# Filler matmuls that keep the tensor engine's clock up during the prologue, with the ScalarE, VectorE and TensorE prologue steps reordered

A Trainium2 kernel in raw Bass, reviewed for correctness before it was run.

## The reference

~~~python
import numpy as np
import jax
import jax.numpy as jnp
def _softmax(x, axis=-1):
    return jax.nn.softmax(x, axis=axis)
def _gelu(x):
    return jax.nn.gelu(x, approximate=True)
def _silu(x):
    return jax.nn.silu(x)
def _sigmoid(x):
    return jax.nn.sigmoid(x)
def _layernorm(x, axis=-1, eps=1e-05):
    m = jnp.mean(x, axis=axis, keepdims=True)
    v = jnp.var(x, axis=axis, keepdims=True)
    return (x - m) / jnp.sqrt(v + eps)
def _scatter_add(tgt, idx, src, axis=0):
    return tgt.at[idx].add(src)
def _segment_sum(src, seg, n):
    return jax.ops.segment_sum(src, seg, n)
kernel_name = 'mk_vit_tower_d1_tok_img256_r4_719273'
def setup_inputs(seed: int=0):
    np.random.seed(seed)
    _w = jnp.asarray
    def _rec_inputs():
        import jax
        import jax.numpy as jnp
        _rk = jax.random.key(seed)
        x = -7.10856e-05 + 0.999911 * jax.random.normal(jax.random.fold_in(_rk, 1), (64, 1, 84, 84), jnp.float32)
        return x
    x = _rec_inputs()
    def _L0_tok_setup():
        import jax, jax.numpy as jnp
        import numpy as np
        INV_SQRT2 = 0.7071067811865476
        def haar_dwt2(x):
            lo = (x[..., ::2] + x[..., 1::2]) * INV_SQRT2
            hi = (x[..., ::2] - x[..., 1::2]) * INV_SQRT2
            cA = (lo[..., ::2, :] + lo[..., 1::2, :]) * INV_SQRT2
            cH = (lo[..., ::2, :] - lo[..., 1::2, :]) * INV_SQRT2
            cV = (hi[..., ::2, :] + hi[..., 1::2, :]) * INV_SQRT2
            cD = (hi[..., ::2, :] - hi[..., 1::2, :]) * INV_SQRT2
            return (cA, (cH, cV, cD))
        def wavedec2_maps(x, levels):
            a = x
            details = []
            for _ in range(levels):
                a, d = haar_dwt2(a)
                details.append(d)
            maps = [a]
            for d in reversed(details):
                maps.extend(d)
            return maps
        key = jax.random.key(seed)
        k1, k2 = jax.random.split(key)
        B, H, W_img = (64, 256, 256)
        x = jax.random.normal(k1, (B, 1, H, W_img), dtype=jnp.float32)
        n_maps = 1 + 3 * 2
        W = jax.random.normal(k2, (n_maps, 64), dtype=jnp.float32) * (1.0 / np.sqrt(n_maps))
        b = jnp.zeros((64,), dtype=jnp.float32)
        return {'x': x, 'W': W, 'b': b}
    _L0_tok_all = _L0_tok_setup()
    _L0_tok_in = {k: v for k, v in _L0_tok_all.items() if k in ('W', 'b')}
    del _L0_tok_all
    def _L0_attn_setup():
        import jax, jax.numpy as jnp
        import numpy as np
        from math import sqrt
        DIM = 64
        key = jax.random.key(seed)
        k1, k2, k3, k4 = jax.random.split(key, 4)
        B, T, D, H, R = (2, 1024, DIM, 8, 32)
        def xavier(k, shape, fan_in, fan_out):
            a = sqrt(6.0 / (fan_in + fan_out))
            return jax.random.uniform(k, shape, jnp.float32, -a, a)
        x = jax.random.normal(k1, (B, T, D), jnp.float32)
        Q = xavier(k2, (H, R, D), D, R)
        K = xavier(k3, (H, R, D), D, R)
        VO = xavier(k4, (H, D, D), D, D)
        return {'x': x, 'Q': Q, 'K': K, 'VO': VO}
    _L0_attn_all = _L0_attn_setup()
    _L0_attn_in = {k: v for k, v in _L0_attn_all.items() if k in ('Q', 'K', 'VO')}
    del _L0_attn_all
    def _L0_ffn_setup():
        import jax, jax.numpy as jnp
        import numpy as np
        E = 8
        K = 2
        D = 64
        H = 128
        DOUT = 64
        EPS = 1e-05
        key = jax.random.key(seed)
        ks = jax.random.split(key, 9)
        s = 0.02
        return {'x': jax.random.normal(ks[0], (4, 2048, D), jnp.float32), 'gamma': 1.0 + 0.05 * jax.random.normal(ks[1], (D,), jnp.float32), 'beta': 0.05 * jax.random.normal(ks[2], (D,), jnp.float32), 'Wr': 0.01 * jax.random.normal(ks[3], (D, E), jnp.float32), 'br': jnp.zeros((E,), jnp.float32), 'W1': s * jax.random.normal(ks[4], (E, D, H), jnp.float32), 'b1': s * jax.random.normal(ks[5], (E, H), jnp.float32), 'W2': s * jax.random.normal(ks[6], (E, H, DOUT), jnp.float32), 'b2': s * jax.random.normal(ks[7], (E, DOUT), jnp.float32)}
    _L0_ffn_all = _L0_ffn_setup()
    _L0_ffn_in = {k: v for k, v in _L0_ffn_all.items() if k in ('gamma', 'beta', 'Wr', 'br', 'W1', 'b1', 'W2', 'b2')}
    del _L0_ffn_all
    return {'x': x, 'L0_tok_W': _L0_tok_in['W'], 'L0_tok_b': _L0_tok_in['b'], 'L0_attn_Q': _L0_attn_in['Q'], 'L0_attn_K': _L0_attn_in['K'], 'L0_attn_VO': _L0_attn_in['VO'], 'L0_ffn_gamma': _L0_ffn_in['gamma'], 'L0_ffn_beta': _L0_ffn_in['beta'], 'L0_ffn_Wr': _L0_ffn_in['Wr'], 'L0_ffn_br': _L0_ffn_in['br'], 'L0_ffn_W1': _L0_ffn_in['W1'], 'L0_ffn_b1': _L0_ffn_in['b1'], 'L0_ffn_W2': _L0_ffn_in['W2'], 'L0_ffn_b2': _L0_ffn_in['b2']}
def reference(x, L0_tok_W, L0_tok_b, L0_attn_Q, L0_attn_K, L0_attn_VO, L0_ffn_gamma, L0_ffn_beta, L0_ffn_Wr, L0_ffn_br, L0_ffn_W1, L0_ffn_b1, L0_ffn_W2, L0_ffn_b2):
    import jax
    import jax.numpy as jnp
    def _L0_tok_ref(x, W, b):
        import jax, jax.numpy as jnp
        import numpy as np
        INV_SQRT2 = 0.7071067811865476
        def haar_dwt2(x):
            lo = (x[..., ::2] + x[..., 1::2]) * INV_SQRT2
            hi = (x[..., ::2] - x[..., 1::2]) * INV_SQRT2
            cA = (lo[..., ::2, :] + lo[..., 1::2, :]) * INV_SQRT2
            cH = (lo[..., ::2, :] - lo[..., 1::2, :]) * INV_SQRT2
            cV = (hi[..., ::2, :] + hi[..., 1::2, :]) * INV_SQRT2
            cD = (hi[..., ::2, :] - hi[..., 1::2, :]) * INV_SQRT2
            return (cA, (cH, cV, cD))
        def wavedec2_maps(x, levels):
            a = x
            details = []
            for _ in range(levels):
                a, d = haar_dwt2(a)
                details.append(d)
            maps = [a]
            for d in reversed(details):
                maps.extend(d)
            return maps
        imgs = x[:, 0]
        B = imgs.shape[0]
        maps = wavedec2_maps(imgs, 2)
        proc = [jax.image.resize(m, (B, 8, 8), method='bilinear') for m in maps]
        feat = jnp.stack(proc, axis=1)
        feat = feat.reshape(B, feat.shape[1], 64).transpose(0, 2, 1)
        return feat @ W + b
    def _L0_attn_ref(x, Q, K, VO):
        import jax, jax.numpy as jnp
        import numpy as np
        from math import sqrt
        DIM = 64
        d = x.shape[-1]
        q = jnp.einsum('btd,hrd->bhtr', x, Q)
        k = jnp.einsum('bud,hrd->bhur', x, K)
        scores = jnp.einsum('bhtr,bhur->bhtu', q, k) / sqrt(d)
        attn = jax.nn.softmax(scores, axis=-1)
        ctx = jnp.einsum('bhtu,bud->bhtd', attn, x)
        out = jnp.einsum('bhtd,hde->bte', ctx, VO)
        return out
    def _L0_ffn_ref(x, gamma, beta, Wr, br, W1, b1, W2, b2):
        import jax, jax.numpy as jnp
        import numpy as np
        E = 8
        K = 2
        D = 64
        H = 128
        DOUT = 64
        EPS = 1e-05
        mu = jnp.mean(x, axis=-1, keepdims=True)
        var = jnp.mean(jnp.square(x - mu), axis=-1, keepdims=True)
        xn = (x - mu) * jax.lax.rsqrt(var + EPS) * gamma + beta
        logits = jnp.einsum('bsd,de->bse', xn, Wr) + br
        top_vals, top_idx = jax.lax.top_k(logits, K)
        w = jax.nn.softmax(top_vals, axis=-1)
        w_full = jnp.einsum('bsk,bske->bse', w, jax.nn.one_hot(top_idx, E, dtype=w.dtype))
        y = jnp.zeros(x.shape[:-1] + (DOUT,), x.dtype)
        for e in range(E):
            h = jax.nn.gelu(jnp.einsum('bsd,dh->bsh', xn, W1[e]) + b1[e], approximate=False)
            y_e = jnp.einsum('bsh,hd->bsd', h, W2[e]) + b2[e]
            y = y + y_e * w_full[..., e, None]
        return y
    h = _L0_tok_ref(x, L0_tok_W, L0_tok_b)
    h = h + _L0_attn_ref(_layernorm(h, axis=-1), L0_attn_Q, L0_attn_K, L0_attn_VO)
    h = h + _L0_ffn_ref(_layernorm(h, axis=-1), L0_ffn_gamma, L0_ffn_beta, L0_ffn_Wr, L0_ffn_br, L0_ffn_W1, L0_ffn_b1, L0_ffn_W2, L0_ffn_b2)
    return h
_drawn_inputs = setup_inputs
def setup_inputs(seed=0):
    import zlib
    import numpy as np
    out = dict(_drawn_inputs(seed))
    spreads = {'L0_tok_b': (0.0, 0.1), 'L0_ffn_br': (0.0, 0.539)}
    factors = {'L0_ffn_gamma': 8.0,
     'L0_ffn_beta': 8.0,
     'L0_ffn_Wr': 8.0,
     'L0_ffn_W1': 7.383,
     'L0_ffn_b1': 29.426,
     'L0_ffn_W2': 6.804,
     'L0_ffn_b2': 32.579}
    for name, (base, spread) in spreads.items():
        noise = np.random.default_rng([zlib.crc32(name.encode()), seed]).standard_normal(out[name].shape)
        drawn = base * np.exp(spread * noise) if base else spread * noise
        out[name] = jnp.asarray(drawn.astype(out[name].dtype))
    for name, factor in factors.items():
        out[name] = (out[name] * factor).astype(out[name].dtype)
    return out
~~~

## The kernel before

This version passed the check below.

Parts that the change does not touch are left out, as marked.

~~~python
import concourse.bass as bass
from concourse import mybir
from contextlib import ExitStack
F32 = mybir.dt.float32
F32R = mybir.dt.float32r
BF16 = mybir.dt.bfloat16
ALU = mybir.AluOpType
ACT = mybir.ActivationFunctionType
AX = mybir.AxisListType
IMGS, PX, T, D = 64, 84, 64, 64
GRID = 8
HEADS, R = 8, 32
EXPERTS, HID = 8, 128
HALVES, PAIRS = 2, 16
NPAIR = HALVES * PAIRS
GP = 4
GCOL = GP * 2 * T
NG = NPAIR // GP
TOK = IMGS * T
MAPS = 7
FROWS = 64
QCOL = 512
NQ = TOK // (2 * QCOL)
EPS = 1e-5
BIG = -3.0e38
MAGIC = 0x5F3759DF
I32 = mybir.dt.int32
X_BANKS = (0, 1, 2, 3, 5, 6, 7, 5)
def vit_block(nc, x, tok_w, tok_b, wq, wk, wvo, gamma, beta, wr, br, w1, b1, w2, b2,
              ops_c, square_c, pick_c, out):
    ctx = ExitStack()
    with ctx:
        def sb(name, shape, dt=F32):
            return ctx.enter_context(nc.sbuf_tensor(name, shape, dt))
        def sem(name):
            return ctx.enter_context(nc.semaphore(name))
        early = sb("early", [128, IMGS * 2 * PX])
        img = early[0:PX // 2, :].rearrange("r (b s w) -> r b s w", b=IMGS, s=2)
        hid = early[:, 0:4 * QCOL].rearrange("p (b c) -> p b c", b=4)
        hw = early[:, 4 * QCOL:8 * QCOL].rearrange("p (b c) -> p b c", b=4)
        yT = early[:, 8 * QCOL:9 * QCOL]
        gq = early[:, 9 * QCOL:17 * QCOL].rearrange("p (b q t) -> p b q t", b=2, q=4)
        xd = early[:, 17 * QCOL:19 * QCOL].rearrange("p (b t) -> p b t", b=2)
        pn = early[:, 19 * QCOL:21 * QCOL].rearrange("p (b t) -> p b t", b=2)
        ops = sb("ops", [PX, 8 * GRID + 4 * FROWS])
        rowop = ops[0:PX // 2, 0:8 * GRID].rearrange("r (s k) -> r s k", s=2)
        colop = ops[:, 8 * GRID:].rearrange("w (r k) -> w r k", r=4)
        t0 = sb("t0", [128, PAIRS, PX])
        t1 = sb("t1", [PX, 16, PAIRS, GRID])
        feat = sb("feat", [128, 2 * PAIRS * GRID])
        square = sb("square", [128, 2 * 128 + 2 * GRID + 1])
        ident = square[:, 0:128]
        fold_f = square[:, 128:256]
        mask = square[:, 256:256 + GRID]
        rev = square[:, 256 + GRID:256 + 2 * GRID]
        one = square[:, 256 + 2 * GRID:]
        wrep = sb("wrep", [128, D])
        wavg = sb("wavg", [128, 1])
        wtok = sb("wtok", [128, GRID, D])
        wmean = sb("wmean", [128, GRID])
        identb = sb("identb", [128, 128], BF16)
        fold = sb("fold", [128, 128], F32R)
        pick_f = sb("pick_f", [24, EXPERTS, 128])
        pick = sb("pick", [24, EXPERTS, 128], BF16)
        h = sb("h", [128, NQ, 2, 4, D])
        xc = sb("xc", [128, NQ, 2, 4, D])
        sq = sb("sq", [128, NQ, 2, 4, D])
        x12 = sb("x12", [128, 8 * NQ, 2, D])
        xT = sb("xT", [128, TOK], F32R)
        xfT = sb("xfT", [128, TOK], F32R)
        mean = sb("mean", [128, 8 * NQ])
        var = sb("var", [128, 8 * NQ])
        hvar = sb("hvar", [128, 8 * NQ])
        rstd = sb("rstd", [128, 8 * NQ])
        tmp = sb("tmp", [128, 8 * NQ])
        gam = sb("gam", [128, 1])
        bet = sb("bet", [128, 1])
        q_s = sb("q_s", [R, HEADS, D])
        k_s = sb("k_s", [R, HEADS, 2, D])
        qk1 = sb("qk1", [128, HEADS * D], F32R)
        qk2 = sb("qk2", [128, HEADS * D], F32R)
        vo = sb("vo", [128, 4, D])
        sc = sb("sc", [128, 2, 512])
        ex = sb("ex", [128, 2, 512])
        pT = sb("pT", [128, 2, 512])
        vv = sb("vv", [128, 2, 2, 4, D])
        mx = sb("mx", [128, 2, HEADS])
# ... lines 88 to 98 left out
        b2p = sb("b2p", [24, 3, D], BF16)
        wr_s = sb("wr_s", [128, EXPERTS])
        wrab = sb("wrab", [128, 2 * EXPERTS], F32R)
        br_s = sb("br_s", [128, EXPERTS])
        brf = sb("brf", [128, EXPERTS])
        lg = sb("lg", [128, 16, EXPERTS])
        lg2 = sb("lg2", [128, 16, EXPERTS])
        oh1 = sb("oh1", [128, 16, EXPERTS])
        oh2 = sb("oh2", [128, 16, EXPERTS])
        ca = sb("ca", [128, 16, EXPERTS])
        top1 = sb("top1", [128, 16])
        top2 = sb("top2", [128, 16])
        at = sb("at", [128, 16])
        lead = sb("lead", [128, 2, 16])
        g1 = sb("g1", [128, 16])
        g2 = sb("g2", [128, 16])
        gp = sb("gp", [128, 16, 3, EXPERTS], BF16)
        gT = sb("gT", [24, TOK], BF16)
        gTs = sb("gTs", [24, 2 * QCOL], BF16)
        banks = ctx.enter_context(nc.psum_tensor("banks", [128, 8, 512], F32))
        ps = [banks[:, b, :] for b in range(8)]
        VPB, TB, OB, SIDE = ps[4], ps[5], ps[6], ps[7]
        YB = ps[6]
        ld_x = [sem(f"ld_x{c}") for c in range(4)]
        ld_row, ld_con, ld_tok, ld_att, ld_ffn, ld_ffp = (sem(n) for n in ("ld_row", "ld_con", "ld_tok", "ld_att", "ld_ffn", "ld_ffp"))
        zeroed, consts, wtok_sb, wprep, bias_mm, bias_sb = (sem(n) for n in ("zeroed", "consts", "wtok_sb", "wprep", "bias_mm", "bias_sb"))
        t0_mm, t0_act, t0_dve, t1_mm, t1_act, t1_dve = (sem(n) for n in ("t0_mm", "t0_act", "t0_dve", "t1_mm", "t1_act", "t1_dve"))
        ft_mm, ft_sb, mean_mm, h_mm, h_sb = (sem(n) for n in ("ft_mm", "ft_sb", "mean_mm", "h_mm", "h_sb"))
        qk_mm, qk_half, qk_sb = sem("qk_mm"), sem("qk_half"), sem("qk_sb")
        dve_step = sem("dve_step")
        centred, squared, normed, part1, part2 = (sem(n) for n in ("centred", "squared", "normed", "part1", "part2"))
        xt_mm, xt_act, xt_dve = sem("xt_mm"), sem("xt_act"), sem("xt_dve")
        x_mm, x_sb, prep_mm, prep_sb = sem("x_mm"), sem("x_sb"), sem("prep_mm"), sem("prep_sb")
        s_mm, mx_done, s_sub, e_done, sm_done, r_done, p_norm = (sem(n) for n in (
            "s_mm", "mx_done", "s_sub", "e_done", "sm_done", "r_done", "p_norm"))
        t_mm, t_sb, v_mm, v_sb, o_mm, o_sb = (sem(n) for n in ("t_mm", "t_sb", "v_mm", "v_sb", "o_mm", "o_sb"))
        side_mm, side_free = sem("side_mm"), sem("side_free")
        join_mm, join_sb, mean_sb, lg_sb, pool_step = (sem(n) for n in ("join_mm", "join_sb", "mean_sb", "lg_sb", "pool_step"))
        rstd_sb, gates_mm, gates_sb = sem("rstd_sb"), sem("gates_mm"), sem("gates_sb")
        lead_v, lead_t, gate_sp = sem("lead_v"), sem("lead_t"), sem("gate_sp")
        gts_sb, u_mm, g_mm, hid_sb, hw_sb, y_mm, y_sb, yt_mm, h_out, stored = (sem(n) for n in (
            "gts_sb", "u_mm", "g_mm", "hid_sb", "hw_sb", "y_mm", "y_sb", "yt_mm", "h_out", "stored"))
        block = ctx.enter_context(nc.Block())
        def halfs(t, f):
            return t[:, 2 * f:2 * f + 2].rearrange("p k a j e -> p (k a j) e")
        def centre(engine, f):
            c = slice(16 * f, 16 * f + 16)
            return engine.tensor_tensor(halfs(xc, f), halfs(h, f), mean[:, c].unsqueeze(2).to_broadcast([128, 16, D]), ALU.subtract)
        def apply(engine, f):
            c = slice(16 * f, 16 * f + 16)
            return engine.tensor_tensor(halfs(sq, f), halfs(xc, f), rstd[:, c].unsqueeze(2).to_broadcast([128, 16, D]), ALU.mult)
        def second_part(engine, f):
            c = slice(16 * f, 16 * f + 16)
            return engine.tensor_tensor(x12[:, c, 1, :], halfs(sq, f), x12[:, c, 0, :], ALU.subtract)
        def gates(engine, link, f):
            up = lambda ap: ap.unsqueeze(2).to_broadcast([128, 16, EXPERTS])
            engine.wait_ge(lead_t, f + 1)
            engine.tensor_scalar(g1[:, :], lead[:, 1, :], 0.5, 0.5, ALU.mult, ALU.add)
# ... lines 157 to 202 left out
        def _(pool):
            pool.memset(wrep[:, :], 0.0).then_inc(zeroed, 1)
            pool.wait_ge(zeroed, 1)
            for f in range(HALVES):
                pool.dma_start(wrep[64 * f:64 * f + MAPS * GRID, :], tok_w.unsqueeze(1).to_broadcast([MAPS, GRID, D])).then_inc(ld_tok, 16)
                pool.dma_start(wrep[64 * f + MAPS * GRID:64 * f + MAPS * GRID + 1, :], tok_b.rearrange("(a e) -> a e", a=1)).then_inc(ld_tok, 16)
            for f in range(2):
# ... lines 210 to 212 left out
                pool.dma_start(wr_s[c, :], wr).then_inc(ld_ffp, 16)
            pool.dma_start(br_s[:, :], br.rearrange("(a e) -> a e", a=1).to_broadcast([128, EXPERTS])).then_inc(ld_ffp, 16)
            for c in range(3):
                pool.dma_start(b2_s[8 * c:8 * c + 8, :], b2).then_inc(ld_ffp, 16)
# ... lines 217 to 233 left out
            def norm(n, b):
                pool.wait_ge(r_done, n + 1)
                pool.tensor_tensor(
                    pn[:, b, :].rearrange("p (q o u) -> p o q u", o=2, u=T),
                    ex[:, b, :].rearrange("p (o q u) -> p o q u", o=2, u=T),
                    rs[:, b, :].rearrange("p (o q) -> p o q", o=2).unsqueeze(3).to_broadcast([128, 2, 4, T]),
                    ALU.mult).then_inc(p_norm, 1)
            norm(0, 0)
# ... lines 242 to 254 left out
        def _(act):
# ... lines 256 to 271 left out
            def residual(f):
                for a in range(2):
# ... lines 274 to 276 left out
                    act.activation(h[:, 2 * f:2 * f + 2, a, :, :], ps[2 + 2 * f + a][:, :].rearrange("p (q j e) -> p q j e", q=2, e=D),
                                   ACT.Copy).then_inc(h_sb, 1)
            def squares(f, count):
                act.wait_ge(centred, count)
                act.activation(halfs(sq, f), halfs(xc, f), ACT.Square).then_inc(squared, 1)
            def first_part(f, count):
                act.wait_ge(normed, count)
                act.activation(x12[:, 16 * f:16 * f + 16, 0, :].bitcast(F32R), halfs(sq, f), ACT.Copy).then_inc(part1, 1)
            def xt_out(c):
                act.wait_ge(xt_mm, c + 1)
                f, q, a = c // 4, (c // 2) % 2, c % 2
                act.activation(
                    xT[:, :].rearrange("p (f m a j i) -> p f a j m i", f=2, m=PAIRS, a=2, i=GRID)[:, f, a, 4 * q:4 * q + 4],
                    ps[X_BANKS[c]][:, :].rearrange("p (j m i) -> p j m i", j=4, i=GRID), ACT.Copy).then_inc(xt_act, 1)
            squares(0, 2)
            residual(1)
            residual(0)
            squares(1, 3)
            first_part(0, 1)
            xt_out(1)
            xt_out(3)
            def x_twice(g, gb):
                act.wait_ge(x_mm, g + 1)
                act.activation(xd[:, gb, :], SIDE[:, :], ACT.Copy).then_inc(x_sb, 1)
            def prep(k, gb, q, bank=VPB):
                act.wait_ge(prep_mm, k + 1)
                act.activation(gq[:, gb, q, :], bank[:, :], ACT.Copy).then_inc(prep_sb, 1)
            def exps(n, b):
                act.wait_ge(s_sub, n + 1)
                act.activation(ex[:, b, :], sc[:, b, :], ACT.Exp).then_inc(e_done, 1)
            def values(n, b):
                act.wait_ge(v_mm, n + 1)
                act.activation(vv[:, b].rearrange("p a q e -> p (a q e)"), VPB[:, :], ACT.Copy).then_inc(v_sb, 1)
            x_twice(0, 0)
            for k in range(6):
                prep(k, k // 4, k % 4, (VPB, ps[2])[k % 2])
            first_part(1, 2)
            exps(0, 0)
            values(0, 0)
            exps(1, 1)
            xt_out(5)
            xt_out(7)
            @on(act)
            def slot(g, gb, p, n, left):
                act.wait_ge(t_mm, n + 1)
                act.activation(pT[:, p % 2, :], TB[:, :], ACT.Copy).then_inc(t_sb, 1)
                if p == 0 and left >= 1:
                    x_twice(g + 1, 1 - gb)
                if p < GP - 1 or left >= 1:
                    values(n + 1, (p + 1) % 2)
                if p < 2 and left >= 1:
                    prep(n + 6, 1 - gb, p + 2)
                if p >= 2 and left >= 2:
                    prep(n + 6, gb, p - 2)
                if p < 2 or left >= 1:
                    exps(n + 2, p % 2)
                if p == GP - 1:
                    act.wait_ge(o_mm, g + 1)
                    act.activation(
                        oT[:, :].rearrange("p (j c) -> p j c", j=GRID)[:, :, bass.ds(g * (GP * GRID), GP * GRID)].rearrange("p j (m i) -> p j m i", i=GRID),
                        OB[:, 0:GP * T].rearrange("p (m j i) -> p j m i", m=GP, j=GRID), ACT.Copy).then_inc(o_sb, 1)
            def input_out(f, c):
                act.wait_ge(side_mm, 6 * f + 1 + c)
                act.activation(xfT[:, f * 2048 + c * 512:f * 2048 + c * 512 + 512], SIDE[:, :], ACT.Copy).then_inc(side_free, 1)
            def lead_out(f):
                act.wait_ge(lead_v, f + 1)
                act.activation(lead[:, 1, :], lead[:, 0, :], ACT.Tanh, scale=0.5).then_inc(lead_t, 1)
# ... lines 344 to 346 left out
            def side(f, step):
                if step == (3, 1)[f]:
                    squares(f, 4 + f)
                if step == (6, 5)[f]:
                    first_part(f, 3 + f)
                first = (8, 7)[f]
                if first <= step < first + 4:
# ... lines 354 to 370 left out
        def _(dve):
# ... lines 372 to 374 left out
                ins.then_inc(dve_step, 1)
                dve.wait_ge(dve_step, steps[0])
            def rsqrt(y, v, half_v, t, first, last):
                if first == 0:
                    dve.tensor_scalar(half_v, v, -0.5, None, ALU.mult)
                    link(dve.tensor_scalar(y.bitcast(I32), v.bitcast(I32), 1, None, ALU.logical_shift_right))
                    link(dve.tensor_scalar(y.bitcast(I32), y.bitcast(I32), -1.0, float(MAGIC), ALU.mult, ALU.add))
                for _ in range(first, last):
                    link(dve.tensor_tensor(t, y, y, ALU.mult))
                    link(dve.tensor_tensor(t, t, half_v, ALU.mult))
                    link(dve.scalar_tensor_tensor(y, t, 1.5, y, op0=ALU.add, op1=ALU.mult))
            def weights(part):
                if part == 0:
                    dve.wait_ge(ld_ffn, 16 * 4)
                    dve.wait_ge(ld_ffp, 16 * 11)
                    link(dve.tensor_scalar(w1a[:, :], w1_s[:, :], gam[:, :], None, ALU.mult))
                    dve.scalar_tensor_tensor(w1b[:, :], w1_s[:, :], gam[:, :], w1a[:, :].bitcast(F32),
                                             op0=ALU.mult, op1=ALU.subtract).then_inc(wprep, 1)
                    link(dve.tensor_scalar(wrab[:, 0:EXPERTS], wr_s[:, :], gam[:, :], None, ALU.mult))
                    dve.scalar_tensor_tensor(wrab[:, EXPERTS:2 * EXPERTS], wr_s[:, :], gam[:, :], wrab[:, 0:EXPERTS].bitcast(F32),
                                             op0=ALU.mult, op1=ALU.subtract).then_inc(wprep, 1)
                if part == 1:
                    dve.wait_ge(bias_mm, 1)
                    dve.tensor_tensor(b1f[:, :], b1_s[:, :], ps[7][:, 128:136], ALU.add).then_inc(bias_sb, 1)
                    dve.tensor_tensor(brf[:, :], br_s[:, :], ps[7][:, 136:144], ALU.add).then_inc(bias_sb, 1)
            dve.wait_ge(ld_con, 16)
            dve.tensor_copy(identb[:, :], ident[:, :]).then_inc(consts, 1)
            dve.tensor_copy(fold[:, :], fold_f[:, :]).then_inc(consts, 1)
            dve.wait_ge(ld_tok, 64)
            link(dve.reduce_sum(wavg[:, :], wrep[:, :], axis=AX.X))
            link(dve.tensor_scalar(wavg[:, :], wavg[:, :], 1.0 / D, None, ALU.mult))
            dve.tensor_scalar(wmean[:, :], mask[:, :], wavg[:, :], None, ALU.mult).then_inc(wtok_sb, 1)
            dve.tensor_tensor(wtok[:, :, :], wrep[:, :].unsqueeze(1).to_broadcast([128, GRID, D]),
                              mask[:, :].unsqueeze(2).to_broadcast([128, GRID, D]), ALU.mult).then_inc(wtok_sb, 1)
            for c in (0, 2):
                dve.wait_ge(t0_mm, c + 1)
                dve.tensor_copy(t0[:, 4 * c:4 * c + 4, :].rearrange("p m w -> p (m w)"), ps[c][:, 0:4 * PX]).then_inc(t0_dve, 1)
            for c in (0, 2):
                dve.wait_ge(t1_mm, c + 1)
                dve.tensor_copy(t1[:, :, 4 * c:4 * c + 4, :].rearrange("w r m i -> w m r i"),
                                ps[4 + c][0:PX, :].rearrange("w (m r i) -> w m r i", m=4, i=GRID)).then_inc(t1_dve, 1)
            weights(0)
            dve.wait_ge(ft_mm, 1)
            dve.tensor_scalar(feat[:, :], ps[0][:, 0:256], one[:, :], None, ALU.add).then_inc(ft_sb, 1)
            dve.wait_ge(qk_half, 1)
            dve.scalar_tensor_tensor(qk2[:, :], ps[1][:, :], 1.0 / 8.0, qk1[:, :].bitcast(F32),
                                     op0=ALU.mult, op1=ALU.subtract).then_inc(qk_sb, 1)
            dve.wait_ge(mean_mm, 1)
            link(dve.tensor_copy(mean[:, :].rearrange("p (f q a j) -> p f q a j", f=2, q=2, a=2)[:, 0],
                                 ps[0][:, 0:16].rearrange("p (a q j) -> p q a j", a=2, q=2)))
            link(dve.tensor_copy(mean[:, :].rearrange("p (f q a j) -> p f q a j", f=2, q=2, a=2)[:, 1],
                                 ps[6][:, 0:16].rearrange("p (a q j) -> p q a j", a=2, q=2)))
            dve.sem_inc(mean_sb, 1)
            for a in range(2):
                    dve.wait_ge(h_mm, a + 1)
                    for q in range(2):
                        k = q
                        ins = dve.tensor_tensor(
                            xc[:, k, a, :, :], ps[2 + a][:, 256 * q:256 * q + 256].rearrange("p (j e) -> p j e", j=4),
                            mean[:, 8 * k + 4 * a:8 * k + 4 * a + 4].unsqueeze(2).to_broadcast([128, 4, D]), ALU.subtract)
                    ins.then_inc(centred, 1)
            def scale(f, count, one_eps, eps):
                c = slice(16 * f, 16 * f + 16)
                dve.wait_ge(squared, count)
                link(dve.reduce_sum(var[:, c], halfs(sq, f), axis=AX.X))
                link(dve.tensor_scalar(var[:, c], var[:, c], one_eps / D, eps, ALU.mult, ALU.add))
            def newton(f, first=0, last=3):
                c = slice(16 * f, 16 * f + 16)
                rsqrt(rstd[:, c], var[:, c], hvar[:, c], tmp[:, c], first, last)
            def xt_out(c):
                dve.wait_ge(xt_mm, c + 1)
                f, q, a = c // 4, (c // 2) % 2, c % 2
                dve.tensor_copy(
                    xT[:, :].rearrange("p (f m a j i) -> p f a j m i", f=2, m=PAIRS, a=2, i=GRID)[:, f, a, 4 * q:4 * q + 4],
                    ps[X_BANKS[c]][:, :].rearrange("p (j m i) -> p j m i", j=4, i=GRID)).then_inc(xt_dve, 1)
            scale(0, 1, 1.0, EPS)
            newton(0)
            apply(dve, 0).then_inc(normed, 1)
            scale(1, 2, 1.0, EPS)
            dve.wait_ge(part1, 1)
            second_part(dve, 0).then_inc(part2, 1)
            weights(1)
            xt_out(0)
            xt_out(2)
            newton(1)
            apply(dve, 1).then_inc(normed, 1)
            def less_max(n, b):
                dve.wait_ge(s_mm, n + 1)
                raw = banks[:, 2 * b:2 * b + 2, 0:256].rearrange("p o (q u) -> p o q u", u=T)
                peak = mx[:, b, :].rearrange("p (o q) -> p o q", o=2)
                dve.reduce_max(peak, raw, axis=AX.X).then_inc(mx_done, 1)
                dve.wait_ge(mx_done, n + 1)
                dve.tensor_tensor(sc[:, b, :].rearrange("p (o q u) -> p o q u", o=2, u=T), raw,
                                  peak.unsqueeze(3).to_broadcast([128, 2, 4, T]), ALU.subtract).then_inc(s_sub, 1)
            def sums(n, b):
                dve.wait_ge(e_done, n + 1)
                dve.reduce_sum(sm[:, b, :], ex[:, b, :].rearrange("p (h u) -> p h u", u=T), axis=AX.X).then_inc(sm_done, 1)
                dve.wait_ge(sm_done, n + 1)
                dve.reciprocal(rs[:, b, :], sm[:, b, :]).then_inc(r_done, 1)
            less_max(0, 0)
            dve.wait_ge(part1, 2)
            second_part(dve, 1).then_inc(part2, 1)
            sums(0, 0)
            less_max(1, 1)
            xt_out(4)
            xt_out(6)
            @on(dve)
            def slot(g, gb, p, n, left):
                if p < GP - 1 or left >= 1:
                    sums(n + 1, (p + 1) % 2)
                if p < 2 or left >= 1:
                    less_max(n + 2, p % 2)
            def first_largest(src, onehot, top):
                up = lambda ap: ap.unsqueeze(2).to_broadcast([128, 16, EXPERTS])
                link(dve.reduce_max(top[:, :], src[:, :, :], axis=AX.X))
                link(dve.tensor_tensor(onehot[:, :, :], src[:, :, :], up(top[:, :]), ALU.is_equal))
                link(dve.tensor_tensor(ca[:, :, :], onehot[:, :, :], rev[:, :].unsqueeze(1).to_broadcast([128, 16, EXPERTS]), ALU.mult))
                link(dve.reduce_max(at[:, :], ca[:, :, :], axis=AX.X))
                link(dve.tensor_tensor(onehot[:, :, :], ca[:, :, :], up(at[:, :]), ALU.is_equal))
            def join(f, q):
                k = 2 * f + q
                bank = SIDE if f == 0 else ps[4 + q]
                dve.wait_ge(join_mm, k + 1)
                hk = h[:, k].rearrange("p a j e -> p j a e")
                dve.tensor_tensor(hk, hk, bank[:, :].rearrange("p (j a e) -> p j a e", j=4, e=D), ALU.add).then_inc(join_sb, 1)
            def means(f):
                c = slice(16 * f, 16 * f + 16)
                dve.wait_ge(join_sb, 2 * f + 2)
                link(dve.reduce_sum(mean[:, c], halfs(h, f), axis=AX.X))
                dve.tensor_scalar(mean[:, c], mean[:, c], 1.0 / D, None, ALU.mult).then_inc(mean_sb, 1)
            def gates_out(f):
                dve.wait_ge(gates_mm, f + 1)
                dve.tensor_copy(gT[:, f * 2048 + 1024:f * 2048 + 2048], YB[0:24, :].bitcast(BF16)).then_inc(gates_sb, 1)
            def side(f, step):
# ... lines 509 to 529 left out
                if step == (12, 11)[f]:
                    dve.wait_ge(side_mm, 6 * f + 5)
                    E3 = [128, 16, EXPERTS]
                    two = SIDE[:, 0:256].rearrange("p (s c n) -> p s c n", c=2, n=EXPERTS)
                    link(dve.tensor_tensor(lg[:, :, :], two[:, :, 0, :], brf[:, :].unsqueeze(1).to_broadcast(E3), ALU.add))
                    dve.tensor_tensor(lg[:, :, :], lg[:, :, :], two[:, :, 1, :], ALU.add).then_inc(lg_sb, 1)
                    dve.wait_ge(lg_sb, f + 1)
# ... lines 537 to 557 left out
                    dve.wait_ge(y_mm, k * 8)
                    if isinstance(k, int):
                        dve.wait_ge(gates_sb, 1)
                dve.tensor_copy(gTs[:, :], gT[:, bass.ds(k * (2 * QCOL), 2 * QCOL)]).then_inc(gts_sb, 1)
                if isinstance(k, int) and k == 0:
                    means(1)
                for n in range(EXPERTS):
                    for a in range(2):
                        b = 2 * (n % 2) + a
                        dve.wait_ge(hid_sb, k * 16 + (2 * n + a + 1))
                        dve.wait_ge(g_mm, k * 16 + (2 * n + a + 1))
                        if n >= 2:
                            dve.wait_ge(y_mm, k * 8 + (n - 1))
                        dve.tensor_tensor(hw[:, b, :], hid[:, b, :], ps[4 + a][:, :], ALU.mult).then_inc(hw_sb, 1)
                    if n == 0 and not (isinstance(k, int) and k == 0):
                        result(k - 1, k)
                    side(n)
            def second_gates():
                gates_out(1)
                dve.wait_ge(side_free, 10)
                dve.wait_ge(gates_sb, 2)
            feed_forward(step, side, second_gates)
            result(NQ - 1, NQ)
        @block.tensor
        def _(pe):
            pe.wait_ge(ld_row, 16)
            for c in range(4):
                pe.wait_ge(ld_x[c], 32)
                for r in range(2):
                    for q in range(4):
                        b = 32 * (q // 2) + 8 * c + q % 2
                        last = pe.matmul(banks[32 * q:32 * q + 32, c, 0:4 * PX], rowop[:, r, :], img[:, b:b + 7:2, r, :],
                                         start=r == 0, stop=r == 1)
                last.then_inc(t0_mm, 1)
            pe.wait_ge(ld_con, 16)
            for c in range(4):
                pe.wait_ge((t0_dve, t0_act)[c % 2], c // 2 + 1)
                for m in range(4):
                    last = pe.transpose(ps[4 + c][0:PX, 128 * m:128 * m + 128], t0[:, 4 * c + m, :], ident[:, :])
                last.then_inc(t1_mm, 1)
            pe.wait_ge(t1_act, 2)
            pe.wait_ge(t1_dve, 2)
            tv = t1[:, :, :, :].rearrange("w (f a r) m i -> w f a r (m i)", f=2, a=2)
            for r in range(4):
                for f in range(HALVES):
                    last = pe.matmul(ps[0][64 * f:64 * f + 64, 0:256], colop[:, r, :], tv[:, f, :, r, :], start=r == 0, stop=r == 3)
            last.then_inc(ft_mm, 1)
            pe.wait_ge(ld_att, 80)
            for hd in range(HEADS):
                last = pe.matmul(ps[1][:, hd * D:(hd + 1) * D], k_s[:, hd, :, :], q_s[:, hd, :], start=True, stop=True)
            last.then_inc(qk_mm, 1)
            pe.wait_ge(ft_sb, 1)
            pe.wait_ge(wtok_sb, 2)
            for m in range(4):
                f, a = m // 2, m % 2
                last = pe.matmul(ps[6 * f][:, 8 * a:8 * a + 8], feat[64 * f:64 * f + 64, 128 * a:128 * a + 128],
                                 wmean[64 * f:64 * f + 64, :], start=True, stop=True)
            last.then_inc(mean_mm, 1)
            for m in range(4):
                f, a = m // 2, m % 2
                pe.matmul(ps[2 + m][:, :], feat[64 * f:64 * f + 64, 128 * a:128 * a + 128],
                          wtok[64 * f:64 * f + 64, :, :].rearrange("k j e -> k (j e)"), start=True, stop=True).then_inc(h_mm, 1)
            pe.wait_ge(ld_ffn, 16 * 4)
            pe.wait_ge(ld_ffp, 16 * 11)
            for n in range(EXPERTS):
                pe.matmul(ps[7][:, 128 + n:129 + n], w1_s[0:D, n * HID:(n + 1) * HID], bet[0:D, :], start=True, stop=True)
            pe.matmul(ps[7][:, 136:144], bet[0:D, :].to_broadcast([D, 128]), wr_s[0:D, :], start=True, stop=True).then_inc(bias_mm, 1)
            def x_turned(c):
                bank = ps[X_BANKS[c]]
                for j in range(4):
                    last = pe.transpose(bank[:, 128 * j:128 * j + 128], x12[:, 4 * c + j, :, :].rearrange("p a e -> p (a e)"), ident[:, :])
                last.then_inc(xt_mm, 1)
            pe.wait_ge(h_sb, 4)
            pe.wait_ge(part2, 1)
            for c in range(4):
                x_turned(c)
            pe.wait_ge(consts, 2)
            pe.wait_ge(qk_sb, 1)
            pe.wait_ge(xt_act, 2)
            pe.wait_ge(xt_dve, 2)
            def x_twice(g):
                pe.matmul(SIDE[:, :], fold[:, :], xT[:, bass.ds(g * GCOL, GCOL)], start=True, stop=True).then_inc(x_mm, 1)
            def prep(g, q, bank=VPB):
                cols = xT[:, bass.ds(g * GCOL, GCOL)]
                w = slice(128 * q, 128 * q + 128)
                pe.matmul(bank[:, :], qk1[:, w], cols, start=True, stop=False)
                pe.matmul(bank[:, :], qk2[:, w], cols, start=False, stop=True).then_inc(prep_mm, 1)
            def scores(n, gb, p, b):
                for o, a in ((0, 0), (1, 1), (1, 0), (0, 1)):
                    t0 = 128 * p + 64 * a
                    last = pe.matmul(banks[64 * a:64 * a + 64, 2 * b + o, 0:256], xd[64 * o:64 * o + 64, gb, t0:t0 + 64],
                                     gq[64 * o:64 * o + 64, gb, :, t0:t0 + 64], start=True, stop=True)
                last.then_inc(s_mm, 1)
            def values(n, gb, p):
                for a in range(2):
                    for o in range(2):
                        t0 = 128 * p + 64 * a
                        last = pe.matmul(VPB[64 * o:64 * o + 64, 256 * a:256 * a + 256], xd[64 * o:64 * o + 64, gb, t0:t0 + 64],
                                         vo[64 * o:64 * o + 64, :, :].rearrange("p q e -> p (q e)"), start=True, stop=True)
                last.then_inc(v_mm, 1)
            pe.wait_ge(bias_sb, 2)
            x_twice(0)
            for k in range(6):
                if k >= 2:
                    pe.wait_ge(prep_sb, k - 1)
                prep(k // 4, k % 4, (VPB, ps[2])[k % 2])
            pe.wait_ge(x_sb, 1)
            scores(0, 0, 0, 0)
            pe.wait_ge(prep_sb, 6)
            scores(1, 0, 1, 1)
            values(0, 0, 0)
            pe.wait_ge(part2, 2)
            for c in range(4, 8):
                if c == 7:
                    pe.wait_ge(xt_dve, 3)
                x_turned(c)
            pe.wait_ge(xt_dve, 4)
            pe.wait_ge(xt_act, 4)
            @on(pe)
            def slot(g, gb, p, n, left):
                total = NPAIR
                if isinstance(n, int):
                    pe.wait_ge(prep_sb, min(n + 6, total))
                else:
                    pe.wait_ge(prep_sb, n + 6)
                if p == 2 and left >= 1:
                    pe.wait_ge(x_sb, g + 2)
                pe.wait_ge(v_sb, n + 1)
                pe.wait_ge(p_norm, n + 1)
                for q in range(4):
                    last = pe.transpose(TB[:, 128 * q:128 * q + 128], pn[:, p % 2, 128 * q:128 * q + 128], ident[:, :])
                last.then_inc(t_mm, 1)
                if p == 0 and left >= 1:
                    if isinstance(n, int) and n > NPAIR // 2:
                        pe.wait_ge(join_sb, 2)
                    x_twice(g + 1)
                if p < GP - 1:
                    values(n + 1, gb, p + 1)
                elif left >= 1:
                    values(n + 1, 1 - gb, 0)
                if p < 2:
                    scores(n + 2, gb, p + 2, p % 2)
# ... lines 700 to 747 left out
            def logits(f):
# ... lines 749 to 751 left out
                for s in range(16):
                    t = f * 2048 + 128 * s
                    last = pe.matmul(SIDE[:, 16 * s:16 * s + 16], xfT[:, t:t + 128], wrab[:, :], start=True, stop=True)
                last.then_inc(side_mm, 1)
            def hidden(k, n):
                for a in range(2):
# ... lines 758 to 760 left out
                    cols = xfT[:, bass.ds(k * (2 * QCOL) + a * QCOL, QCOL)]
                    pe.matmul(ps[b][:, :], w1a[:, n * HID:(n + 1) * HID], cols, start=True, stop=False)
                    pe.matmul(ps[b][:, :], w1b[:, n * HID:(n + 1) * HID], cols, start=False, stop=True).then_inc(u_mm, 1)
            def side(f, step):
                if f == 0 and step < 2:
# ... lines 766 to 775 left out
            def step(k, side):
                def spread(n):
                    for a in range(2):
                        if n >= 1:
                            pe.wait_ge(hw_sb, k * 16 + (2 * (n - 1) + a + 1))
                        pe.matmul(ps[4 + a][:, :], pick[:, n, :], gTs[:, a * QCOL:(a + 1) * QCOL], start=True, stop=True).then_inc(g_mm, 1)
                first = isinstance(k, int) and k == 0
                if not first:
# ... lines 784 to 833 left out
def _resize(n, m):
    import numpy as np
    at = (np.arange(m) + 0.5) * n / m - 0.5
    w = np.maximum(0.0, 1.0 - np.abs(at[:, None] - np.arange(n)[None]) * m / n)
    return w / w.sum(1, keepdims=True)
def _constants():
    import numpy as np
# ... lines 841 to 853 left out
    rev = np.tile(EXPERTS - np.arange(EXPERTS), (128, 1))
    fold = np.tile(np.eye(D), (2, 2))
    mask, one = np.zeros((2, FROWS, GRID)), np.zeros((2, FROWS, 1))
    mask[:, :MAPS * GRID] = np.tile(np.eye(GRID), (MAPS, 1))
# ... lines 858 to 864 left out
_INS = ['x', 'L0_tok_W', 'L0_tok_b', 'L0_attn_Q', 'L0_attn_K', 'L0_attn_VO', 'L0_ffn_gamma', 'L0_ffn_beta', 'L0_ffn_Wr',
        'L0_ffn_br', 'L0_ffn_W1', 'L0_ffn_b1', 'L0_ffn_W2', 'L0_ffn_b2']
_CONST = ['ops', 'square', 'pick']
def kernel(**inputs):
# ... lines 869 to 875 left out
    for name, a in given:
        arrays[f"in_{name}_dram"] = a
        args.append(nc.dram_tensor(f"in_{name}_dram", a.shape, _mybir.dt.from_np(a.dtype), kind="ExternalInput").ap())
    args.append(nc.dram_tensor("out_dram", (IMGS, T, D), _mybir.dt.float32, kind="ExternalOutput").ap())
# ... lines 880 to 883 left out
~~~

## The change

The change aims to shorten the prologue by keeping the PE array active while it would otherwise wait on DMA and on other engines, so that its clock is released before the real matmuls arrive. VectorE fills a small bf16 tile of ones, and `keep_busy` issues 9, 3 and 16 dummy 128x128x512 matmuls at three idle points into bank 7, whose result is never used. The second half of the layer norm is also brought forward: `first_part(1, 2)` and `second_part(dve, 1)` run earlier, `values(0, 0, 0)` follows the remaining x transposes, and `weights(0)` leaves the critical path.

~~~diff
--- before.py
+++ after.py
@@ -24,8 +24,9 @@
 EPS = 1e-5
 BIG = -3.0e38
 MAGIC = 0x5F3759DF
 I32 = mybir.dt.int32
+BUSY = (9, 3, 16)
 X_BANKS = (0, 1, 2, 3, 5, 6, 7, 5)
 def vit_block(nc, x, tok_w, tok_b, wq, wk, wvo, gamma, beta, wr, br, w1, b1, w2, b2,
               ops_c, square_c, pick_c, out):
     ctx = ExitStack()
@@ -58,8 +59,9 @@
         wavg = sb("wavg", [128, 1])
         wtok = sb("wtok", [128, GRID, D])
         wmean = sb("wmean", [128, GRID])
         identb = sb("identb", [128, 128], BF16)
+        busy = sb("busy", [128, 128], BF16)
         fold = sb("fold", [128, 128], F32R)
         pick_f = sb("pick_f", [24, EXPERTS, 128])
         pick = sb("pick", [24, EXPERTS, 128], BF16)
         h = sb("h", [128, NQ, 2, 4, D])
@@ -120,8 +122,9 @@
         VPB, TB, OB, SIDE = ps[4], ps[5], ps[6], ps[7]
         YB = ps[6]
         ld_x = [sem(f"ld_x{c}") for c in range(4)]
         ld_row, ld_con, ld_tok, ld_att, ld_ffn, ld_ffp = (sem(n) for n in ("ld_row", "ld_con", "ld_tok", "ld_att", "ld_ffn", "ld_ffp"))
+        busy_sb = sem("busy_sb")
         zeroed, consts, wtok_sb, wprep, bias_mm, bias_sb = (sem(n) for n in ("zeroed", "consts", "wtok_sb", "wprep", "bias_mm", "bias_sb"))
         t0_mm, t0_act, t0_dve, t1_mm, t1_act, t1_dve = (sem(n) for n in ("t0_mm", "t0_act", "t0_dve", "t1_mm", "t1_act", "t1_dve"))
         ft_mm, ft_sb, mean_mm, h_mm, h_sb = (sem(n) for n in ("ft_mm", "ft_sb", "mean_mm", "h_mm", "h_sb"))
         qk_mm, qk_half, qk_sb = sem("qk_mm"), sem("qk_half"), sem("qk_sb")
@@ -308,15 +311,16 @@
                 act.wait_ge(v_mm, n + 1)
                 act.activation(vv[:, b].rearrange("p a q e -> p (a q e)"), VPB[:, :], ACT.Copy).then_inc(v_sb, 1)
             x_twice(0, 0)
             for k in range(6):
+                if k == 3:
+                    first_part(1, 2)
                 prep(k, k // 4, k % 4, (VPB, ps[2])[k % 2])
-            first_part(1, 2)
             exps(0, 0)
+            xt_out(5)
+            xt_out(7)
             values(0, 0)
             exps(1, 1)
-            xt_out(5)
-            xt_out(7)
             @on(act)
             def slot(g, gb, p, n, left):
                 act.wait_ge(t_mm, n + 1)
                 act.activation(pT[:, p % 2, :], TB[:, :], ACT.Copy).then_inc(t_sb, 1)
@@ -396,8 +400,9 @@
                 if part == 1:
                     dve.wait_ge(bias_mm, 1)
                     dve.tensor_tensor(b1f[:, :], b1_s[:, :], ps[7][:, 128:136], ALU.add).then_inc(bias_sb, 1)
                     dve.tensor_tensor(brf[:, :], br_s[:, :], ps[7][:, 136:144], ALU.add).then_inc(bias_sb, 1)
+            dve.memset(busy[:, :], 1.0).then_inc(busy_sb, 1)
             dve.wait_ge(ld_con, 16)
             dve.tensor_copy(identb[:, :], ident[:, :]).then_inc(consts, 1)
             dve.tensor_copy(fold[:, :], fold_f[:, :]).then_inc(consts, 1)
             dve.wait_ge(ld_tok, 64)
@@ -412,9 +417,8 @@
             for c in (0, 2):
                 dve.wait_ge(t1_mm, c + 1)
                 dve.tensor_copy(t1[:, :, 4 * c:4 * c + 4, :].rearrange("w r m i -> w m r i"),
                                 ps[4 + c][0:PX, :].rearrange("w (m r i) -> w m r i", m=4, i=GRID)).then_inc(t1_dve, 1)
-            weights(0)
             dve.wait_ge(ft_mm, 1)
             dve.tensor_scalar(feat[:, :], ps[0][:, 0:256], one[:, :], None, ALU.add).then_inc(ft_sb, 1)
             dve.wait_ge(qk_half, 1)
             dve.scalar_tensor_tensor(qk2[:, :], ps[1][:, :], 1.0 / 8.0, qk1[:, :].bitcast(F32),
@@ -470,15 +474,16 @@
                 dve.wait_ge(e_done, n + 1)
                 dve.reduce_sum(sm[:, b, :], ex[:, b, :].rearrange("p (h u) -> p h u", u=T), axis=AX.X).then_inc(sm_done, 1)
                 dve.wait_ge(sm_done, n + 1)
                 dve.reciprocal(rs[:, b, :], sm[:, b, :]).then_inc(r_done, 1)
-            less_max(0, 0)
             dve.wait_ge(part1, 2)
             second_part(dve, 1).then_inc(part2, 1)
+            less_max(0, 0)
             sums(0, 0)
             less_max(1, 1)
             xt_out(4)
             xt_out(6)
+            weights(0)
             @on(dve)
             def slot(g, gb, p, n, left):
                 if p < GP - 1 or left >= 1:
                     sums(n + 1, (p + 1) % 2)
@@ -579,8 +584,13 @@
             feed_forward(step, side, second_gates)
             result(NQ - 1, NQ)
         @block.tensor
         def _(pe):
+            def keep_busy(count):
+                for _ in range(count):
+                    pe.matmul(ps[7][:, :], busy[:, :], busy[:, :].unsqueeze(1).to_broadcast([128, 4, 128]), start=True, stop=True)
+            pe.wait_ge(busy_sb, 1)
+            keep_busy(BUSY[0])
             pe.wait_ge(ld_row, 16)
             for c in range(4):
                 pe.wait_ge(ld_x[c], 32)
                 for r in range(2):
@@ -594,8 +604,9 @@
                 pe.wait_ge((t0_dve, t0_act)[c % 2], c // 2 + 1)
                 for m in range(4):
                     last = pe.transpose(ps[4 + c][0:PX, 128 * m:128 * m + 128], t0[:, 4 * c + m, :], ident[:, :])
                 last.then_inc(t1_mm, 1)
+            keep_busy(BUSY[1])
             pe.wait_ge(t1_act, 2)
             pe.wait_ge(t1_dve, 2)
             tv = t1[:, :, :, :].rearrange("w (f a r) m i -> w f a r (m i)", f=2, a=2)
             for r in range(4):
@@ -621,8 +632,9 @@
             pe.wait_ge(ld_ffp, 16 * 11)
             for n in range(EXPERTS):
                 pe.matmul(ps[7][:, 128 + n:129 + n], w1_s[0:D, n * HID:(n + 1) * HID], bet[0:D, :], start=True, stop=True)
             pe.matmul(ps[7][:, 136:144], bet[0:D, :].to_broadcast([D, 128]), wr_s[0:D, :], start=True, stop=True).then_inc(bias_mm, 1)
+            keep_busy(BUSY[2])
             def x_turned(c):
                 bank = ps[X_BANKS[c]]
                 for j in range(4):
                     last = pe.transpose(bank[:, 128 * j:128 * j + 128], x12[:, 4 * c + j, :, :].rearrange("p a e -> p (a e)"), ident[:, :])
@@ -664,14 +676,14 @@
             pe.wait_ge(x_sb, 1)
             scores(0, 0, 0, 0)
             pe.wait_ge(prep_sb, 6)
             scores(1, 0, 1, 1)
-            values(0, 0, 0)
             pe.wait_ge(part2, 2)
             for c in range(4, 8):
                 if c == 7:
                     pe.wait_ge(xt_dve, 3)
                 x_turned(c)
+            values(0, 0, 0)
             pe.wait_ge(xt_dve, 4)
             pe.wait_ge(xt_act, 4)
             @on(pe)
             def slot(g, gb, p, n, left):
~~~

## The check

The check is the build for the chip, then a run in the instruction-level simulator with its race detector on. The run must end, and the outputs must be finite and agree with the reference within bounds. The ways it can end:

A. it passes
B. a data race: two accesses to the same memory (SBUF, PSUM or DRAM) that nothing orders, a PSUM bank conflict among them
C. a semaphore race: a wait that different increments can meet, or an increment or clear that is not ordered with a wait and can change what the wait sees
D. deadlock or hang: instructions wait on each other for ever, whether the build finds the cycle, the simulator stops, or the run times out
E. NaN or inf turns up in an output or on the way
F. wrong values: finite, but they differ from the reference by more than the check allows
G. a read of memory that was never written or still holds another tile's data, or an access out of bounds
H. the build refuses the kernel: no space, an operand or instruction that the hardware rules do not allow, or a check of the builder such as low-precision accumulation
I. the chip stops the program with an error

## The review, before the run

**Bank 7, the filler's target.** `keep_busy` writes `ps[7][:, :]`, all 128 partitions and 512 columns, and contains no wait. Each of its three call sites therefore needs bank 7 to hold nothing live.

- `keep_busy(BUSY[0])` runs before any other PSUM use. The next writer of bank 7 is the c = 3 transpose group, also on PE and in program order. Its operand is ordered by `pe.wait_ge(busy_sb, 1)` against the single `dve.memset(...).then_inc(busy_sb, 1)`. This site is safe.

- `keep_busy(BUSY[1])` comes right after the four transpose groups into `ps[4 + c][0:PX, ...]`. Group c = 3 is bank 7, partitions 0 to 83, columns 0 to 511. VectorE evacuates only `for c in (0, 2)`. PE waits for `t1_act` to reach 2, so ScalarE evacuates c = 1 and 3; its lines are not shown, but the c = 3 data exists only in bank 7. The wait that protects this read, `pe.wait_ge(t1_act, 2)`, stands after the filler. Once `t1_mm` reaches 4, ScalarE may read bank 7 while PE is free to write it. Nothing orders the two. The PSUM page of the Trainium skill treats a TensorE write beside a ScalarE read in one bank and quadrant as a collision. Three 512-column matmuls take about 0.65 µs warm or 1.3 µs cold, and they start immediately behind the transposes, so the overlap is practically certain. Data read after the overwrite would be 128.0, the sum of 128 ones.

- `keep_busy(BUSY[2])` follows the bias matmuls, which leave results in `ps[7][:, 128:136]` and `ps[7][:, 136:144]`. VectorE reads them in `weights(1)` after `dve.wait_ge(bias_mm, 1)`, well after `bias_mm` fires: `scale(0)`, `newton(0)`, `apply` and `second_part` come first. PE waits on `bias_sb` only before `x_twice(0)`, later than the filler. The 16 matmuls overwrite columns 128 to 143 with no ordering against that read. This is a second, independent race, and `b1f` and `brf` could pick up 128.0.

Before the change both reads were covered, because PE's next write to bank 7 came after the `t1_act` wait and after `pe.wait_ge(bias_sb, 2)` respectively.

**Reordering, checked for deadlock.**
- ScalarE's `first_part(1, 2)` before prep 3 needs `normed` = 2. VectorE reaches `apply(dve, 1)` without needing any prep, so this holds.
- VectorE's `part1` = 2 wait before `less_max(0, 0)` is met by that `first_part`.
- `xt_out(5)` and `xt_out(7)` now precede `values(0, 0)`, which matches PE issuing `values(0, 0, 0)` after `x_turned(4..7)`.
- `x_turned(7)` needs `xt_dve` = 3. That comes from VectorE's `xt_out(4)`, behind `sums(0, 0)` and `less_max(1, 1)`. Their inputs are `e_done` = 1 and `s_mm` = 2, both produced earlier. There is no cycle.
- `weights(0)` at its new place feeds `wprep`. The shown bias matmuls read `w1_s` and `wr_s` directly, so they do not wait for it.

**Buffers moved in time.** Bank 4 is free for `values(0)` because `prep_sb` = 6 is awaited first. `x_turned(6)` into bank 7 follows `x_sb` = 1. Both are safe.

**Shapes and build.** The moving operand is `[128, 4, 128]` with a zero step, giving 512 columns in one fp32 bank. The existing t0 matmuls already pair a 3-D moving operand with a 2-D output. `busy` adds 256 bytes per partition. SBUF looks nearly full, but some allocations are not shown, so a small space risk remains.

**Semaphores.** `busy_sb` has one increment and one wait. The other counts do not change.

**Least trusted place:** `keep_busy(BUSY[1])` directly before `pe.wait_ge(t1_act, 2)`, closely followed by `keep_busy(BUSY[2])`. The race detector should stop on bank 7 between PE and ScalarE before any value is compared.

Chances: A 2%, B 92%, C 0.5%, D 1%, E 0.5%, F 2%, G 0.5%, H 1%, I 0.5%.

Forecast: B

## The result

The version failed with a data race.

~~~text
PsumBankConflict: PSUM bank conflict (core 0): Activation READ(banks) and the earlier PE WRITE(banks) both use PSUM bank 7, partitions 0-31, and nothing orders them: the earlier instruction is PE instruction #60 and engine Activation is only synchronized with PE instructions through #57. Two engines may not access one 2048-byte PSUM bank within the same 32-partition quadrant at the same time, reads included and whether or not their bytes overlap (here partitions 0-127 on PE and 0-83 on Activation): the bank is one single-ported RAM per partition and the hardware does not arbitrate. On trn2 the NEFF runs to completion and NRT reports TRAINIUM_NC_ERROR_TYPE_PSUM_COLLISION (NRT_EXEC_COMPLETED_WITH_ERR, code 1004), a colliding read can return corrupted data and a colliding Activation or DVE write is mostly dropped; measured for every pairing of a PE write, an Activation read or write and a DVE read or write in one block, clean across quadrants and across banks. Order the two with a semaphore wait, or put them on different banks. (neuron-cc's scheduler fences such pairs, in a pass concourse does not run; Tile serializes the accesses to each PSUM bank.)
Prior Instruction I-1528 :  PE Matmult out=[dt.float32@banks_set+3584:[[4096, 128], [1, 512]]] in=[dt.bfloat16@busy_set:[[128, 128], [0, 4], [1, 128]], dt.bfloat16@busy_set:[[128, 128], [1, 128]]] start_tensor_calc=True stop_tensor_calc=True tile_size=(128, 128) tile_position=(0, 0) 
Current Instruction I-220 : ACT Activation wait:S[t1_mm]>=4 out=[dt.float32@t1_set+96:[[2048, 84], [8, 4], [128, 16], [1, 8]]] in=[dt.float32@banks_set+3584:[[4096, 84], [1, 512]], 0, 1, 0] func=ActivationFunctionType.Copy  update:S[t1_act]++1
~~~

## The repair

A later version passed the same check. Against the failing version:

~~~diff
--- before.py
+++ after.py
@@ -19,19 +19,19 @@
 TOK = IMGS * T
 MAPS = 7
 FROWS = 64
 QCOL = 512
 NQ = TOK // (2 * QCOL)
 EPS = 1e-5
 BIG = -3.0e38
 MAGIC = 0x5F3759DF
 I32 = mybir.dt.int32
-BUSY = (9, 3, 16)
+BUSY = (0, 0, 0)
 X_BANKS = (0, 1, 2, 3, 5, 6, 7, 5)
 def vit_block(nc, x, tok_w, tok_b, wq, wk, wvo, gamma, beta, wr, br, w1, b1, w2, b2,
               ops_c, square_c, pick_c, out):
     ctx = ExitStack()
     with ctx:
         def sb(name, shape, dt=F32):
             return ctx.enter_context(nc.sbuf_tensor(name, shape, dt))
         def sem(name):
             return ctx.enter_context(nc.semaphore(name))
~~~

## Why

**The lines at fault.** `keep_busy(BUSY[1])` stands directly after the four transpose groups and before `pe.wait_ge(t1_act, 2)`. The helper contains no wait, and every matmul in it writes `ps[7][:, :]`, which is the whole of bank 7.

At that point bank 7 is live. The loop `ps[4 + c][0:PX, 128 * m:128 * m + 128]` has just put the c = 3 transposes there. They must stay intact until ScalarE copies them into `t1`.

**Reading the message.** The ScalarE instruction reads `banks_set+3584`, and 3584 = 7 x 512, so it is bank 7. It writes `t1_set+96`. With GRID = 8, 96 is pair index 12 = 4 * 3, so this is the c = 3 evacuation. It waits for `S[t1_mm]>=4` and adds 1 to `t1_act`.

The PE count matches the code. There are 9 fillers, 4 x 2 x 4 = 32 row matmuls and 4 x 4 = 16 transposes, which makes 57. Counted from 1 without waits, #57 is the last transpose, the one that raises `t1_mm` to 4. #58 to #60 are the three fillers of `BUSY[1]`, so #60 is the third.

That is why ScalarE is "only synchronized with PE instructions through #57". Its wait orders it after the transposes and says nothing about the fillers. In the other direction, PE reaches `pe.wait_ge(t1_act, 2)` only after issuing the fillers. PE writes partitions 0-127 and ScalarE reads 0-83. The message names the first shared quadrant, 0-31.

**A second unordered pair.** `keep_busy(BUSY[2])` follows the bias matmuls into `ps[7][:, 128:136]` and `ps[7][:, 136:144]`. VectorE reads those columns in `weights(1)`, and PE waits on `bias_sb` only later, before `x_twice(0)`. The code shows no order between the fillers and that read. The run stopped earlier, so no tool message confirms this one.

**The repair.** `BUSY = (0, 0, 0)` makes all three loops empty. The second zero removes the reported conflict. The third removes the pair on the bias columns. The first is not needed by anything shown, because those nine fillers run before any other use of bank 7. No run of a version with only the first nine kept is shown.

This cures the race, since the offending writes are gone, but it also gives up the filler. What stays is the `busy` tile, its memset, one wait and a loop that does nothing. The reordering of `first_part`, `xt_out`, `values`, `less_max` and `weights(0)` is unchanged in the passing version, so it had no part in the failure.

**Keeping the filler (not run).** At the second site banks 1 to 3 are free, because the waits on `t0_dve` and `t0_act` before the transposes cover their readers. The fillers could go into one of them. At the third site each bank holds a result whose reader PE has not yet awaited. There a wait must come first, for example `pe.wait_ge(bias_sb, 2)` ahead of fillers into bank 7. VectorE raises `bias_sb` only after it raises `part2` to 1, however, so fillers behind that wait would no longer fill PE's wait for `part2`.

No timing is shown, so whether the filler would have helped is open.

## On a chip

Yes, it would do harm: the Trainium skill's PSUM page reports that a TensorE write overlapping a ScalarE read in one bank and quadrant raises `PSUM_COLLISION`, ends the run with status 1004 and can return wrong data. Even without overlap in time, the code shows that a late ScalarE read would take the filler's 128.0 in place of the c = 3 transposes, and `weights(1)` would likewise add it into `b1f` and `brf`. No run on a chip is shown.

## The review in hindsight

The review forecast the right class, the right bank, the two engines and the call site that the detector named. The deciding step was to ask at each call of `keep_busy` what bank 7 held and who still had to read it. It then saw that "The wait that protects this read, `pe.wait_ge(t1_act, 2)`, stands after the filler."

ScalarE's line for c = 3 is among the lines left out. The review inferred it from `for c in (0, 2)` on VectorE and from PE's count of 2 on `t1_act`. The tool's `t1_set+96` and `update:S[t1_act]++1` bear this out.

Its clearance of the reordering, with no cycle found and buffers free in time, is supported by the repaired version, which keeps that order and passes. Its second race, on the bias columns, remains a reading of the code, since the check stopped at the first. The small space risk it left open did not arise, as the build went through.

## What to carry to other kernels

Dummy work that writes PSUM is a real writer: at every place it is called, list what the target bank holds, who still reads it, and whether the wait for that reader stands before the dummy write. Inserting instructions between a producer and the wait for its consumer can break an order that the old instruction sequence gave for free. A consumer's wait on a semaphore that a compute instruction of the producer raises covers the producer's compute instructions up to that one, not those issued after it on the same engine. "The result is never used" does not help, because the detector counts any two accesses by different engines to one bank and quadrant that nothing orders.
